# A change to a kernel

A Trainium2 kernel in raw Bass. Each change is traced through the code before it is run; then its result is given, and at the end why.

## The inputs

From the reference program:

~~~python
kernel_name = 'mk_flamingo_gated_d1_seqx_r8_35eb1a'
~~~

The reference program's inputs, by name, type and shape:

~~~text
x: float32 [32, 128, 128]
ctx_1024: float32 [32, 128, 128]
g_xattn: float32 [1]
g_ffn: float32 [1]
L0_ffn_in_proj_w: float32 [384, 128]
L0_ffn_in_proj_b: float32 [384]
L0_ffn_out_proj_w: float32 [128, 128]
L0_ffn_out_proj_b: float32 [128]
L0_ffn_gate_w: float32 [8, 128]
L0_ffn_gate_b: float32 [8]
L0_ffn_expert_w: float32 [8, 128, 128]
L0_ffn_expert_b: float32 [8, 128]
L0_ffn_ln1_w: float32 [128]
L0_ffn_ln1_b: float32 [128]
L0_ffn_ln2_w: float32 [128]
L0_ffn_ln2_b: float32 [128]
~~~

## The kernel

This version passes the check below. Parts that the changes do not touch are left out, as marked.

~~~python
from contextlib import ExitStack
import numpy as np
import concourse.bass as bass
from concourse import mybir
ALU = mybir.AluOpType
ACT = mybir.ActivationFunctionType
AX_X = mybir.AxisListType.X
F32 = mybir.dt.float32
BF16 = mybir.dt.bfloat16
P = 128
B = 32
H = 16
D = P // H
HS = H // 2
NE = 8
HALF = NE // 2
G = 2
W = G * P
GROUPS = B // G
TILES = G * 4
HEADS = 4
# ... lines 22 to 26 left out
STACK = SLOTS + 1
LAG = 13
AV_LAG = LAG + 2
# ... lines 30 to 38 stand in the diff
DRAIN = LAST_TILE + 1
DRAINS = 8
WHOLE = PAIRED // 4 - 2
# ... lines 42 to 44 left out
SCALE = float(D) ** -0.5
EPS = 1e-5
MASKED = -1e30
def gated_block_kernel(nc, x, ctx_in, g_x, g_f, wq_t, wk_t, wv_t, wo_t, bq, bk, bv, bo,
# ... lines 49 to 51 left out
    with es:
        def sb(name, shape, dt=F32):
            return es.enter_context(nc.sbuf_tensor(name, shape, dt))
        def sem(name):
            return es.enter_context(nc.semaphore(name))
        idf = sb("idf", [P, P])
# ... lines 58 to 71 left out
        x_all = sb("x_all", [P, B, P]); c_all = sb("c_all", [P, B, P])
        xn2_all = sb("xn2_all", [P, B, P]); att_all = c_all
        qk = [sb(f"qk{i}", [P, HS, 2, W], BF16) for i in range(RING)]
        krow = sb("krow", [P, W], BF16)
        qrow = [sb(f"qrow{i}", [P, W], BF16) for i in range(2)]
        vaug = [sb(f"vaug{i}", [P, G, H, 48]) for i in range(RING)]
# ... lines 78 to 81 left out
        txr = sb("txr", [P, 2 * W])
        r32 = sb("r32", [P, 2 * W])
        part = [sb(f"part{i}", [P, 2 * PARTS, W], BF16) for i in range(2)]
        nm = [sb(f"nm{i}", [P, H]) for i in range(2)]
        mr = [sb(f"mr{i}", [P, H]) for i in range(2)]
        mst = [[sb(f"mst{y}{i}", [P, P], BF16) for i in range(2)] for y in range(2)]
# ... lines 88 to 94 stand in the diff
        st_bank = [ps(f"st_bank{i}", [P, 512]) for i in range(2)]
        u_bank = [ps(f"u_bank{i}", [P, 512]) for i in range(2)]
        t_bank = ps("t_bank", [P, 512])
        m_bank = ps("m_bank", [P, 512])
        m_bank_b = m_bank[:, :].bitcast(BF16)
        c_idf = sem("identity_loaded"); c_idb = sem("small_identity_loaded"); c_gates = sem("gates_loaded")
        c_tanh = sem("tanh_ready"); c_half = sem("exponent_set"); c_two = sem("expert_bias_zeroed")
        c_mst = sem("max_stacks_set"); c_low = [sem(f"lower_set{i}") for i in range(RING)]; c_val = [sem(f"value_columns_set{i}") for i in range(RING)]
        c_late = sem("later_constants_loaded"); c_l2 = sem("last_norm_gated"); c_w = sem("weights_permuted")
        c_zero = sem("rows_zeroed"); c_mz = sem("max_stacks_zeroed"); c_rows = sem("constant_rows_set"); c_krow = sem("constant_rows_stacked")
        x_in = [sem(f"x_loaded{i}") for i in range(AHEAD)]
        stat = sem("stats"); rstd_s = sem("rstd_steps"); ln = sem("ln_applied"); ln2 = sem("ln_second_applied"); perm = sem("context_permuted")
        rope = sem("rope_steps"); vx = sem("x_values"); vy = sem("y_values")
        tr = sem("transposed"); txr_s = sem("y_inputs_t_copied"); proj = sem("y_qk_projected")
        vproj = sem("y_v_projected"); h0_s = sem("high_parts"); r_s = sem("rests_of_high")
        h1_s = sem("middle_parts"); h2_s = sem("low_parts")
        stk = [sem(f"stacks_written{i}") for i in range(RING)]; sc = sem("scores"); mx = sem("maxima")
# ... lines 112 to 118 stand in the diff
        def in_y(u):
            return GROUPS <= u < UNITS
        def is_seq(q):
            return 0 <= q < SEQS
# ... lines 123 to 128 stand in the diff
        def one(t, q):
            return t[:, q % B, :]
        def stacked(u):
            return 16 * STACK * (u // RING + 1)
        def high_parts(u):
            return u + 1 if u < GROUPS else 2 * (u + 1) - GROUPS
        def rows_done(u):
            return (u + 1) * G if u < GROUPS else GROUPS * G + u - GROUPS + 1
        def row(sp, dst, src, semaphore):
            n = src.shape[0]
            sp.dma_start(dst, src.rearrange("(o n) -> o n", o=1).broadcast_to([dst.shape[0], n])
                         ).then_inc(semaphore, 16)
        def value_columns(engine, i):
            engine.memset(vaug[i][:, :, :, :], 0.0).then_inc(c_low[i], 1)
            engine.wait_ge(c_low[i], 1)
            engine.memset(vaug[i][:, :, :, 16 + D:17 + D], 1.0).then_inc(c_val[i], 1)
        def load_one(queue, u, dst, src):
            queue.dma_start(pair(dst, u), pair(src.rearrange("b s d -> s b d"), u)).then_inc(x_in[u % AHEAD], 16)
# ... lines 147 to 151 left out
        def later_constants(sp, first, end):
# ... lines 153 to 157 left out
            for i in range(first, end):
# ... lines 159 to 167 left out
                elif i == LATER - 1:
                    sp.dma_start(ebs[NE:G * NE, P:W], exp_b).then_inc(c_late, 16)
# ... lines 170 to 183 left out
            return qk[(q // G) % RING][SLOTS:P:8, :, 0, (q % G) * P:(q % G + 1) * P]
        def transposed_bank(m):
# ... lines 186 to 194 stand in the diff
                if 0 <= u < UNITS:
                    if u >= RING:
                        sp.wait_ge(st, (u - RING + 1) * TILES)
                    sp.dma_start(qk[u % RING][SLOTS:P:8, :, 0, :], qrow[in_y(u)][:, :]).then_inc(stk[u % RING], 16)
                    sp.wait_ge(h0_s, high_parts(u))
# ... lines 200 to 205 left out
                if AHEAD <= s + 7 < GROUPS:
# ... lines 207 to 212 left out
            sp.wait_ge(mts_s, SEQS)
            sp.wait_ge(mrow[q % 2], 16 * (q // 2))
            sp.dma_start(max_row(q), mts[q % 2][:, :]).then_inc(mrow[q % 2], 16)
        def pool_attention(pool, early):
            def deviation(u):
                pool.wait_ge(stat, (u + 1) * 4)
                if u >= 2:
                    pool.wait_ge(ln, rows_done(u - 2))
                by = 1.0 / SCALE ** 2 if in_x(u) else 1.0
                pool.tensor_scalar(ve[u % 2][:, :], mv[u % 2][:, :, 1], by, EPS * by,
                                   ALU.mult, ALU.add).then_inc(rstd_s, 1)
                pool.wait_ge(rstd_s, u * 2 + 1)
                pool.tensor_tensor(rstd[u % 2][:, :], ve[u % 2][:, :], mhalf[:, :], ALU.pow).then_inc(rstd_s, 1)
            def second_row(u):
                pool.wait_ge(rstd_s, u * 2 + 2)
                pool.tensor_scalar(one(xn2_all, u * G + 1), one(x_all, u * G + 1), mv[u % 2][:, 1, 0:1],
                                   rstd[u % 2][:, 1:2], ALU.subtract, ALU.mult).then_inc(ln2, 1)
# ... lines 230 to 235 left out
            def rotate(u, step):
# ... lines 237 to 255 left out
            def add_attention_bias(u):
                pool.wait_ge(tr, u + 1)
                pool.tensor_tensor(pair(xn2_all, u), pair(xn2_all, u), bob[:, :].unsqueeze(1).broadcast_to([P, G, P]),
                                   ALU.add).then_inc(biased, 1)
            def middle_part(u):
                pool.wait_ge(r_s, high_parts(u))
                pool.tensor_scalar(part[u % 2][:, 1:2 * PARTS:PARTS, :], r32[:, :].rearrange("c (o t) -> c o t", o=2), 1.0, 0.0,
                                   ALU.mult, ALU.add).then_inc(h1_s, 1)
            def low_part(u):
                pool.wait_ge(h1_s, u + 1)
                pool.tensor_tensor(part[u % 2][:, 2:2 * PARTS:PARTS, :], r32[:, :].rearrange("c (o t) -> c o t", o=2),
                                   part[u % 2][:, 1:2 * PARTS:PARTS, :], ALU.subtract).then_inc(h2_s, 1)
            def max_split(q):
                b = q % 2
                to = mst[q >= B][b][:, :].rearrange("q (half p hs) -> q half p hs", half=2, hs=HS)
# ... lines 271 to 275 left out
                pool.tensor_scalar(to[:, :, 0, :], whole, 1.0, 0.0, ALU.mult, ALU.add).then_inc(ms, 1)
                pool.wait_ge(ms, 4 * q + 1)
                pool.tensor_tensor(rest, whole, to[:, :, 0, :], ALU.subtract).then_inc(ms, 1)
                pool.wait_ge(ms, 4 * q + 2)
# ... lines 280 to 288 stand in the diff
                    pool.wait_ge(c_late, 16 * LATER)
# ... lines 290 to 321 stand in the diff
        def pe_attention(pe, early):
            def transpose_inputs(u):
                if in_x(u):
                    pe.wait_ge(ln, (u + 1) * G)
                    pe.wait_ge(perm, u + 1)
                    srcs = [xp[u % 2][:, 0, :], xp[u % 2][:, 1, :], cp[u % 2][:, 0, :], cp[u % 2][:, 1, :]]
# ... lines 328 to 337 stand in the diff
            def project(u):
                pe.wait_ge(txr_s, u - GROUPS + 1)
# ... lines 340 to 348 stand in the diff
                rows = slice(64 * half, 64 * half + 64)
                outs = slice(64 * block, 64 * block + 64)
                to = bank[outs, :].rearrange("p (j k) -> p j k", j=HEADS)[:, :, outs]
                pe.matmul(to, idb[rows, rows], mask[rows, rows].unsqueeze(1).broadcast_to([64, HEADS, 64]),
                          start=True, stop=False, skip_group_check=True)
            def product(bank, n, j, keys_first, quarters):
                u, t = divmod(n, TILES)
# ... lines 356 to 362 left out
                for outs in (slice(0, 64), slice(64, P)) if quarters else (slice(0, P),):
                    ins = pe.matmul(to[outs, :], fixed[:, outs], moving,
                                    start=not masked, stop=True, skip_group_check=masked)
                return ins
            def scores(n, m):
# ... lines 368 to 387 left out
                for j in range(HEADS):
                    if n is not None:
                        ins = product(s_bank[n % 2], n, j, False, quarters)
                        if j == HEADS - 1:
                            ins.then_inc(sc, 1)
                    if m is not None:
                        ins = product(st_bank[m % 2], m, j, True, quarters)
                        if j == HEADS - 1:
                            ins.then_inc(st, 1)
            def scores_of_two(m):
# ... lines 398 to 406 left out
                for j in range(HEADS):
                    for half in range(2):
                        ins = product(transposed_bank(m + half), m + half, j, True, True)
                        if j == HEADS - 1:
                            ins.then_inc(st, 1)
            def av(m):
                u, t = divmod(m, TILES)
                b, r, half = t // 4, (t % 4) // 2, t % 2
                pe.wait_ge(ex, m + 1)
                if t == 0:
                    if in_y(u):
                        pe.wait_ge(vy, u - GROUPS + 1)
# ... lines 419 to 425 stand in the diff
                    ins = pe.matmul(u_bank[b][32 * j:32 * j + 32, r * P:(r + 1) * P], v, pt[m % 4][:, j, :],
                                    start=half == 0, stop=half == 1, skip_group_check=True)
                ins.then_inc(av_s, 1)
            def transpose_max(q):
# ... lines 430 to 438 stand in the diff
                    ins = pe.transpose(u_bank[q % 2][:, W + r * P:W + (r + 1) * P], us[q % 2][:, r * P:(r + 1) * P],
                                       idf[:, :])
                ins.then_inc(ut, 1)
            for n in range(FIRST_SLOT, DRAIN):
                s, t = divmod(n, TILES)
                if n == 0:
                    pe.wait_ge(c_krow, 16 * RING)
                    pe.wait_ge(c_idb, 16)
# ... lines 447 to 482 stand in the diff
                if m - 2 < LAST_TILE:
                    av(m - 2)
                    av(m - 1)
        def act_attention(act, early):
            def high_part(u):
                if in_x(u):
                    act.wait_ge(tr, u + 1)
                else:
                    act.wait_ge(proj, u - GROUPS + 1)
                if u >= 2:
                    act.wait_ge(stk[(u - 2) % RING], stacked(u - 2))
                if in_x(u):
                    act.activation(part[u % 2][:, 0:2 * PARTS:PARTS, :],
                                   t_bank[:, :].rearrange("c (o t) -> c o t", o=2), ACT.Copy).then_inc(h0_s, 1)
                else:
                    for o, bias in enumerate((bqsc, bks)):
                        act.activation(part[u % 2][:, PARTS * o, :], t_bank[:, o * W:(o + 1) * W], ACT.Identity,
                                       bias=bias[:, :]).then_inc(h0_s, 1)
            def copy_inputs_t(u):
                act.wait_ge(tr, u + 1)
                if u > GROUPS:
                    act.wait_ge(vproj, u - GROUPS)
                act.activation(txr[:, :], t_bank[:, :], ACT.Copy).then_inc(txr_s, 1)
            def values(u):
                act.wait_ge(x_in[u % AHEAD], 32 * (u // AHEAD + 1))
                if u >= RING:
                    act.wait_ge(av_s, (u - RING + 1) * TILES)
                else:
                    act.wait_ge(c_val[u], 1)
                act.activation(vaug[u % RING][:, :, :, 16:16 + D],
                               pair(c_all, u).rearrange("k b (h d) -> k b h d", d=D), ACT.Copy).then_inc(vx, 1)
# ... lines 514 to 519 left out
            def copy_max(q):
# ... lines 521 to 523 left out
                act.activation(mts[q % 2][:, :], m_bank_b[:, 0:P], ACT.Copy).then_inc(mts_s, 1)
                act.wait_ge(mts_s, q + 1)
                act.dma_start(max_row(q), mts[q % 2][:, :]).then_inc(mrow[q % 2], 16)
            def copy_u(q):
                act.wait_ge(av_s, 4 * q + 4)
                if q >= 2:
                    act.wait_ge(ut, q - 1)
                act.activation(us[q % 2][:, :], u_bank[q % 2][:, 0:W], ACT.Copy).then_inc(ucopy, 1)
            for n in range(FIRST_SLOT, DRAIN):
                s, t = divmod(n, TILES)
                if s == LATE_STEP and t == TILES - 1:
                    act.wait_ge(c_late, 16 * LATER)
                    for dst, src, by in ((wqp, wq, SCALE), (wkp, wk, 1.0)):
                        act.activation(dst[:, :].rearrange("i (half d hs) -> i half d hs", half=2, hs=HS),
                                       src[:, :].rearrange("i (d hs half) -> i half d hs", half=2, hs=HS),
# ... lines 539 to 564 stand in the diff
                if m < LAST_TILE:
                    exp(m)
                    exp(m + 1)
                early(n)
        def dve_attention(dve, early):
            def statistics(u):
                if in_x(u):
                    dve.wait_ge(x_in[u % AHEAD], 32 * (u // AHEAD + 1))
                else:
                    dve.wait_ge(res, (u - GROUPS + 1) * G)
                if u >= 2:
                    dve.wait_ge(ln, rows_done(u - 2))
                if in_y(u - 2):
                    dve.wait_ge(ln2, u - 2 - GROUPS + 1)
                for b in range(G):
                    dve.bn_stats(stats[u % 2][:, b, :], one(x_all, u * G + b)).then_inc(stat, 1)
# ... lines 581 to 583 left out
            def normalised(u):
                dve.wait_ge(rstd_s, u * 2 + 2)
                if u >= 2:
                    dve.wait_ge(tr, u - 1)
                for b in range(G):
                    dve.tensor_scalar(xp[u % 2][:, b, :].rearrange("q (x hs) -> q x hs", hs=HS),
                                      one(x_all, u * G + b).rearrange("q (hs x) -> q x hs", hs=HS),
                                      mv[u % 2][:, b, 0:1], rstd[u % 2][:, b:b + 1],
                                      ALU.subtract, ALU.mult).then_inc(ln, 1)
            def first_row(u):
                dve.wait_ge(rstd_s, u * 2 + 2)
                dve.tensor_scalar(one(xn2_all, u * G), one(x_all, u * G), mv[u % 2][:, 0, 0:1],
                                  rstd[u % 2][:, 0:1], ALU.subtract, ALU.mult).then_inc(ln, 1)
            def rest_of_high(u):
                dve.wait_ge(h0_s, high_parts(u))
                if u >= 1:
                    dve.wait_ge(h2_s, u)
                if in_x(u):
                    dve.tensor_tensor(r32[:, :].rearrange("c (o t) -> c o t", o=2),
                                      t_bank[:, :].rearrange("c (o t) -> c o t", o=2),
                                      part[u % 2][:, 0:2 * PARTS:PARTS, :], ALU.subtract).then_inc(r_s, 1)
                else:
                    for o, bias in enumerate((bqsc, bks)):
                        dve.scalar_tensor_tensor(out=r32[:, o * W:(o + 1) * W], in0=t_bank[:, o * W:(o + 1) * W],
                                                 scalar=bias[:, 0:1], in1=part[u % 2][:, PARTS * o, :],
# ... lines 609 to 617 stand in the diff
                q, t = divmod(n, 4)
                r, half = t // 2, t % 2
                dve.wait_ge(sc, n + 1)
                if t == 0 and q >= 2:
                    dve.wait_ge(ms, 4 * (q - 2) + 4)
                first = HS * half + HEADS * r
# ... lines 624 to 645 stand in the diff
                dve.tensor_copy(mts[q % 2][:, :], m_bank_b[:, 0:P]).then_inc(mts_s, 1)
            def copy_u(q):
                dve.wait_ge(av_s, 4 * q + 4)
                dve.wait_ge(ut, q - 1)
                dve.tensor_copy(us[q % 2][:, :], u_bank[q % 2][:, 0:W]).then_inc(ucopy, 1)
            for n in range(FIRST_SLOT, DRAIN):
                s, t = divmod(n, TILES)
                if n == TILES:
                    dve.wait_ge(c_tanh, 1)
                if s == LATE_STEP + 2 and t == 0:
                    dve.wait_ge(c_late, 16 * LATER)
# ... lines 657 to 670 stand in the diff
                    value_columns(dve, 0)
                if n == FIRST_SLOT + TILES + 2:
# ... lines 673 to 687 stand in the diff
                if n == 4 * WHOLE + U_NORM:
                    normalise(WHOLE)
                if d == 0:
                    copy_max(SEQS - 1)
                early(n)
                if d % 2 == 0:
                    copy_u(WHOLE + 1 + d // 2)
                else:
                    normalise(WHOLE + 1 + d // 2)
        def rstd_of(pool, v_in, v_eps, r_out, semaphore, k):
            pool.tensor_scalar(v_eps, v_in, 1.0, EPS, ALU.mult, ALU.add).then_inc(semaphore, 1)
# ... lines 699 to 716 left out
        z_ot = sem("z_att_transposed"); z_otc = sem("z_att_t_copied")
# ... lines 718 to 724 left out
        H1 = 1 + 2 * G
# ... lines 726 to 734 left out
        def logit_columns(g):
            first = 0 if g else W
# ... lines 737 to 751 left out
        def z_pe(pe):
            def transpose_att(g, gc):
                i = gc % 2
                pe.wait_ge(norm, B + (g + 1) * G)
# ... lines 756 to 761 stand in the diff
                    ins = pe.transpose(t_bank[:, b * P:(b + 1) * P], one(att_all, g * G + b), idf[:, :])
                ins.then_inc(z_ot, 1)
            def project(g, gc):
# ... lines 765 to 771 stand in the diff
                    dst = m_bank[:, b * P:(b + 1) * P]
                    ins = pe.matmul(dst, zo_t[i][:, b * P:(b + 1) * P], wo[:, :], start=True, stop=True)
                ins.then_inc(z_proj, 1)
            def transpose_n(g, gc):
# ... lines 776 to 781 stand in the diff
                for b in range(G):
                    ins = pe.transpose(t_bank[:, b * P:(b + 1) * P], zn[i][:, b, :], idf[:, :])
                ins.then_inc(z_nt, 1)
            def logits(g, gc):
                i = gc % 2
                pe.wait_ge(z_x1c, g + 1)
                if gc == 1:
                    pe.wait_ge(norm, SEQS - 1)
                if gc >= 1:
                    pe.wait_ge(z_gate, (g - 1) * GATE + 1)
                    pe.wait_ge(z_gtc, g)
                for b in range(G):
                    ins = pe.matmul(logit_columns(g)[:, b * NE:(b + 1) * NE], zx1t[i][:, b * P:(b + 1) * P], gwt[:, :],
                                    start=True, stop=True)
                ins.then_inc(z_lg, 1)
            def experts(g, gc, k):
# ... lines 798 to 805 left out
                for b in range(G):
                    ins = pe.matmul(e_bank[b][k][:, :], zx1t[i][:, b * P:(b + 1) * P],
# ... lines 808 to 815 left out
            def gated_sum(g, gc):
# ... lines 817 to 825 left out
                for e in range(HALF // 2):
                    ins = pe.matmul(dst.rearrange("q (b d) -> q b d", b=G), idf[:, :], zyp[:, :, e, :],
# ... lines 828 to 838 left out
            def body(s, c):
# ... lines 840 to 851 left out
                if in_z(c, 0):
                    project(s, c)
                if in_z(c, 1):
# ... lines 855 to 872 stand in the diff
                if n == DRAIN + 7:
                    experts(0, 0, 1)
                    transpose_att(2, 2)
                    gates_t(0, 0)
            def steps():
                project(2, 2)
                logits(1, 1)
# ... lines 880 to 882 left out
        def z_act(act):
            def copy_att(g, gc):
# ... lines 885 to 888 left out
                act.activation(zo_t[i][:, :], t_bank[:, 0:W], ACT.Copy).then_inc(z_otc, 1)
            def copy_x1(g, gc):
                i = gc % 2
                act.wait_ge(z_nt, g + 1)
                if gc >= 2:
                    act.wait_ge(z_y[1], g - 1)
                act.activation(zx1t[i][:, :], t_bank[:, 0:W], ACT.Identity, bias=l1bc[:, :],
                               scale=l1wc[:, :]).then_inc(z_x1c, 1)
# ... lines 897 to 903 left out
            def gates_exp(g, gc):
                act.wait_ge(z_gate, g * GATE + 2)
                for b in range(G):
                    ins = act.activation(zp[:, b, :], zl[:, b, :], ACT.Exp, bias=zm[:, b:b + 1])
                ins.then_inc(z_exp, 1)
# ... lines 909 to 914 left out
            def gate_experts(g, gc):
# ... lines 916 to 920 left out
                for b in range(G):
                    for e in range(HALF):
                        ins = act.activation(zyg[:, b, e, :], e_bank[b][1][:, e * P:(e + 1) * P], ACT.Copy,
                                             scale=zg[i][:, b, HALF + e:HALF + e + 1])
                ins.then_inc(z_yg, 1)
            def gate_last_experts(g, gc):
# ... lines 927 to 930 left out
                for e in range(HALF):
                    for b in range(G):
                        ins = act.activation(zyg[:, b, e, :], e_bank[b][1][:, e * P:(e + 1) * P], ACT.Copy,
                                             scale=zg[i][:, b, HALF + e:HALF + e + 1])
                    ins.then_inc(z_yg, 1)
            def body(s, c):
                if in_z(c, 2):
                    gates_exp(s - 2, c - 2)
# ... lines 939 to 946 left out
                if in_z(c, 1):
                    copy_x1(s - 1, c - 1)
# ... lines 949 to 963 stand in the diff
                    copy_gates(0, 0)
                    gate_experts(0, 0)
# ... lines 966 to 975 left out
        def z_dve(dve):
            def attention_sum(g, gc):
                i = gc % 2
                dve.wait_ge(z_proj, g + 1)
                dve.wait_ge(biased, g + 1)
                dve.tensor_tensor(zh[i][:, :, :], m_bank[:, 0:W].rearrange("q (b d) -> q b d", b=G),
                                  zpair(xn2_all, g), ALU.add).then_inc(z_h, 1)
                dve.wait_ge(z_h, g * H1 + 1)
                for b in range(G):
                    dve.bn_stats(zst[i][:, b, :], zh[i][:, b, :]).then_inc(z_h, 1)
                dve.wait_ge(z_h, g * H1 + 1 + G)
                for b in range(G):
                    dve.bn_aggr(zmv[i][:, b, :], zst[i][:, b, :]).then_inc(z_h, 1)
            def normalise1(g, gc):
                i = gc % 2
                dve.wait_ge(z_rs, (g + 1) * 2)
                if gc >= 2:
                    dve.wait_ge(z_nt, g - 1)
                    dve.wait_ge(z_x1, (g - 2) * 2 + 1)
                for b in range(G):
                    dve.tensor_scalar(zn[i][:, b, :], zh[i][:, b, :], zmv[i][:, b, 0:1], zrs[i][:, b:b + 1],
                                      ALU.subtract, ALU.mult).then_inc(z_n, 1)
# ... lines 998 to 1076 left out
            def body(s, c):
# ... lines 1078 to 1083 left out
                if in_z(c, 1):
                    normalise1(s - 1, c - 1)
                if in_z(c, 2):
                    experts(s - 2, c - 2)
                if in_z(c, 0):
                    attention_sum(s, c)
                if in_z(c, 3):
                    all_experts(s - 3, c - 3)
                    if s - 3 == LAST - 1:
                        weigh(LAST - 1)
                    if s - 3 == LAST:
                        close(LAST - 1)
# ... lines 1096 to 1111 stand in the diff
            def steps():
                attention_sum(2, 2)
                z_steps(body)
            return early, steps
        def z_pool(pool):
            def x1(g, gc):
                i = gc % 2
                pool.wait_ge(z_n, (g + 1) * G)
                pool.tensor_tensor(zw[:, :, :], zn[i][:, :, :], l1w[:, :].unsqueeze(1).broadcast_to([P, G, P]),
                                   ALU.mult).then_inc(z_x1, 1)
                pool.wait_ge(z_x1, g * 2 + 1)
                if gc >= 2:
                    pool.wait_ge(z_acc, (g - 2) * ACC + G)
                pool.tensor_tensor(zx1[i][:, :, :], zw[:, :, :], l1b[:, :].unsqueeze(1).broadcast_to([P, G, P]),
                                   ALU.add).then_inc(z_x1, 1)
# ... lines 1127 to 1138 left out
            def factor1(g, gc):
                i = gc % 2
                pool.wait_ge(z_h, (g + 1) * H1)
                if gc >= 2:
                    pool.wait_ge(z_n, (g - 1) * G)
                rstd_of(pool, zmv[i][:, :, 1], zve[i][:, :], zrs[i][:, :], z_rs, g * 2)
# ... lines 1145 to 1154 left out
            def body(s, c):
# ... lines 1156 to 1163 left out
                if in_z(c, 0):
                    factor1(s, c)
                if in_z(c, 3) and s - 3 < LAST:
                    factor2(s - 3, c - 3)
            def early(n):
                if n == DRAIN - 18:
                    for t in (l2w, l2b):
                        pool.tensor_scalar(t[:, :], t[:, :], tg[:, 1:2], 0.0, ALU.mult, ALU.add).then_inc(c_l2, 1)
                    pool.wait_ge(c_l2, 2)
                g = n - DRAIN + 17
# ... lines 1174 to 1186 stand in the diff
                z_steps(body)
            return early, steps
# ... lines 1189 to 1192 left out
        def _(sp):
            load_one(sp, 0, x_all, x)
            sp.dma_start(idf[:, :], ident).then_inc(c_idf, 16)
            load_one(sp, 1, x_all, x)
# ... lines 1197 to 1286 left out
~~~

## The check

Each version is built for the chip and then run in the instruction-level simulator with its race detector on. The run must end, and the outputs must be finite and agree with the reference within bounds. A version can fail by a data race, a semaphore race, a deadlock, NaN or inf, wrong values, a read of memory that it has not written, or a refusal by the build. The simulator fills memory that was never written with NaN and refuses most reads of bytes that still belong to an earlier tile.

## Change 1, to the kernel above

~~~diff
--- before.py
+++ after.py
@@ -30,9 +30,12 @@
 U_COPY = AV_LAG + 4
 U_TURN = U_COPY + 1
 U_NORM = U_COPY + 2
-U_ADD = U_COPY + 3
+PAIR_TURN = TILES + AV_LAG + 2
+PAIR_NORM = PAIR_TURN + 1
+PAIR_ADD = PAIR_TURN + 2
 UNITS = 2 * GROUPS
 SEQS = UNITS * G
+APART = SEQS - 6
 LAST_TILE = UNITS * TILES
 FIRST_SLOT = -3 * TILES
 PAIRED = LAST_TILE + 1 - LAG
@@ -88,7 +91,7 @@
         mts = [sb(f"mts{i}", [P, P], BF16) for i in range(2)]
         pt = [sb(f"pt{i}", [P, HEADS, P]) for i in range(4)]
         us = [sb(f"us{i}", [P, W]) for i in range(2)]
-        rec = [sb(f"rec{i}", [P, H]) for i in range(2)]; ao = [sb(f"ao{i}", [P, P]) for i in range(2)]
+        rec = [sb(f"rec{i}", [P, H]) for i in range(2)]; ao = [sb(f"ao{i}", [P, G, P]) for i in range(2)]; recs = sb("recs", [P, G * H])
         def ps(name, shape, dt=F32):
             return es.enter_context(nc.psum_tensor(name, shape, dt))
         s_bank = [ps(f"s_bank{i}", [P, 512]) for i in range(2)]
@@ -112,7 +115,7 @@
         ms = sem("max_split_steps"); mt = sem("max_transposed"); mts_s = sem("max_t_copied")
         mrow = [sem(f"max_rows_written{b}") for b in range(2)]
         st = sem("scores_t"); ex = sem("exponentials"); av_s = sem("av")
-        ucopy = sem("u_copied"); ut = sem("u_transposed"); rec_s = sem("reciprocal"); norm = sem("normalised")
+        ucopy = sem("u_copied"); ut = sem("u_transposed"); rec_s = sem("reciprocal"); recs_s = sem("pair_reciprocals"); norm = sem("normalised")
         res = sem("x_residual_added"); biased = sem("attention_bias_added")
         def in_x(u):
             return 0 <= u < GROUPS
@@ -123,6 +126,9 @@
         def seq_at(n, delay):
             q, r = divmod(n - delay, 4)
             return q if r == 0 and is_seq(q) else None
+        def turned_unit(n, delay):
+            v, r = divmod(n - delay, TILES)
+            return v if r == 0 and 0 <= v < APART // G else None
         def pair(t, u):
             g = u % GROUPS
             return t[:, g * G:(g + 1) * G, :]
@@ -186,9 +192,9 @@
             if m < PAIRED:
                 return st_bank[m % 2]
             return (s_bank, st_bank)[(m - PAIRED) // 2 % 2][m % 2]
-        def seq_between(n, delay):
+        def seq_between(n, delay, first):
             q = seq_at(n, delay)
-            return q if q is not None and q <= WHOLE else None
+            return q if q is not None and first <= q <= WHOLE else None
         def sp_attention(sp):
             for s in range(FIRST_SLOT // TILES, UNITS):
                 u = s + 2
@@ -280,9 +286,9 @@
                 pool.tensor_scalar(to[:, :, 1, :], rest, 1.0, 0.0, ALU.mult, ALU.add).then_inc(ms, 1)
                 pool.wait_ge(ms, 4 * q + 3)
                 pool.tensor_tensor(to[:, :, 2, :], rest, to[:, :, 1, :], ALU.subtract).then_inc(ms, 1)
-            def add_residual(q):
-                pool.wait_ge(norm, q + 1)
-                pool.tensor_tensor(one(x_all, q), one(x_all, q), ao[q % 2][:, :], ALU.add).then_inc(res, 1)
+            def add_residual(v):
+                pool.wait_ge(norm, (v + 1) * G)
+                pool.tensor_tensor(pair(x_all, v), pair(x_all, v), ao[v % 2][:, :, :], ALU.add).then_inc(res, G)
             for n in range(FIRST_SLOT, DRAIN):
                 s, t = divmod(n, TILES)
                 if s == LATE_STEP + 1 and t == 0:
@@ -290,32 +296,33 @@
                 q = seq_at(n, 4)
                 if q is not None:
                     max_split(q)
-                q = seq_at(n, U_ADD)
-                if q is not None and q < B:
-                    add_residual(q)
-                if in_y(s + 3):
+                v = turned_unit(n, PAIR_ADD)
+                if v is not None and in_x(v):
+                    add_residual(v)
+                if 0 <= s + 1 < UNITS:
+                    if t == 0:
+                        middle_part(s + 1)
                     if t == 1:
-                        second_row(s + 3)
-                        rotate(s + 3, 0)
-                    if t == 2:
-                        rotate(s + 3, 1)
-                        rotate(s + 3, 2)
-                if 0 <= s + 2 < UNITS:
-                    if t == (4 if in_x(s + 2) else 5):
-                        middle_part(s + 2)
-                    if t == (5 if in_x(s + 2) else 6):
-                        low_part(s + 2)
-                if in_y(s + 2) and t == 3:
-                    add_attention_bias(s + 2)
-                if in_y(s + 3) and t == 5:
-                    rotate(s + 3, 3)
-                if in_y(s + 4) and t == 7:
-                    deviation(s + 4)
+                        low_part(s + 1)
                 if in_x(s + 3):
                     if t == 5:
                         deviation(s + 3)
                     if t == 6:
                         permute_context(s + 3)
+                if in_y(s + 4) and t == 5:
+                    deviation(s + 4)
+                if in_y(s + 3):
+                    if t == 2:
+                        second_row(s + 3)
+                    if t == 3:
+                        rotate(s + 3, 0)
+                    if t == 5:
+                        rotate(s + 3, 1)
+                        rotate(s + 3, 2)
+                    if t == 6:
+                        rotate(s + 3, 3)
+                if in_y(s + 2) and t == 7:
+                    add_attention_bias(s + 2)
                 early(n)
             for n in range(DRAIN, DRAIN + DRAINS):
                 early(n)
@@ -328,10 +335,10 @@
                 else:
                     pe.wait_ge(rope, (u - GROUPS + 1) * 4)
                     srcs = [xr[:, 0, :], xr[:, 1, :], one(xn2_all, u * G), one(xn2_all, u * G + 1)]
-                if u > GROUPS:
-                    pe.wait_ge(vy, u - GROUPS)
-                elif u >= 1:
+                if u >= 1:
                     pe.wait_ge(r_s, high_parts(u - 1))
+                if u >= 5:
+                    pe.wait_ge(norm, (u - 4) * G)
                 for i, a in enumerate(srcs):
                     ins = pe.transpose(t_bank[:, i * P:(i + 1) * P], a, idf[:, :])
                 ins.then_inc(tr, 1)
@@ -340,9 +347,9 @@
                 pe.matmul(t_bank[:, 0:W], wqp[:, :], txr[:, 0:W], start=True, stop=True)
                 pe.matmul(t_bank[:, W:2 * W], wkp[:, :], txr[:, 0:W], start=True, stop=True).then_inc(proj, 1)
             def project_v(u):
-                pe.wait_ge(r_s, high_parts(u))
-                for b in range(G):
-                    ins = pe.matmul(t_bank[:, b * P:(b + 1) * P], txr[:, (G + b) * P:(G + b + 1) * P], wv[:, :],
+                pe.wait_ge(mts_s, (u - 2) * G)
+                for b in range(G):
+                    ins = pe.matmul(m_bank[:, W + b * P:W + (b + 1) * P], txr[:, (G + b) * P:(G + b + 1) * P], wv[:, :],
                                     start=True, stop=True)
                 ins.then_inc(vproj, 1)
             def triangle(bank, mask, block, half):
@@ -419,7 +426,11 @@
                     else:
                         pe.wait_ge(vx, u + 1)
                 if t % 4 == 0 and m >= TILES:
-                    pe.wait_ge(norm, m // 4 - 1)
+                    q = m // 4 - G
+                    if q < APART:
+                        pe.wait_ge(ucopy, q + 1)
+                    else:
+                        pe.wait_ge(norm, q + 1)
                 for j in range(HEADS):
                     h = 2 * (HEADS * r + j) + half
                     v = vaug[u % RING][:, b, h, 16 * (1 - half):16 * (1 - half) + 32]
@@ -430,9 +441,20 @@
                 pe.wait_ge(ms, 4 * q + 4)
                 if q >= 1:
                     pe.wait_ge(mts_s, q)
-                if q >= SEQS - 2:
-                    pe.wait_ge(z_h, (q - SEQS + 2) * H1 + 1)
+                if SEQS - 3 <= q < SEQS - 1:
+                    pe.wait_ge(z_h, (q - SEQS + 3) * H1 + 1)
+                if q % G == 1 and in_y((q + 3) // G):
+                    pe.wait_ge(vy, (q + 3) // G - GROUPS + 1)
                 pe.transpose(m_bank_b[:, 0:P], mst[q >= B][q % 2][:, :], idb[:, :]).then_inc(mt, 1)
+            def transpose_pair(v):
+                pe.wait_ge(ucopy, (v + 1) * G)
+                pe.wait_ge(r_s, high_parts(min(v + 4, UNITS - 1)))
+                if v == APART // G - 1:
+                    pe.wait_ge(z_otc, 2)
+                for b in range(G):
+                    for r in range(2):
+                        ins = pe.transpose(t_bank[:, b * W + r * P:b * W + (r + 1) * P], us[b][:, r * P:(r + 1) * P], idf[:, :])
+                    ins.then_inc(ut, 1)
             def transpose_u(q):
                 pe.wait_ge(ucopy, q + 1)
                 for r in range(2):
@@ -447,36 +469,35 @@
                 if s == LATE_STEP + 2 and t == 0:
                     pe.wait_ge(c_late, 16 * LATER)
                     pe.wait_ge(c_w, 3)
-                q = seq_at(n, 6)
-                if q is not None:
-                    transpose_max(q)
                 tile_n = n if 0 <= n < LAST_TILE else None
                 tile_m = n - LAG if 0 <= n - LAG < LAST_TILE else None
                 if tile_n is not None or tile_m is not None:
                     scores(tile_n, tile_m)
                 if 0 <= n - AV_LAG < LAST_TILE:
                     av(n - AV_LAG)
-                q = seq_between(n, U_TURN)
+                v = turned_unit(n, PAIR_TURN)
+                if v is not None:
+                    transpose_pair(v)
+                q = seq_between(n, U_TURN, APART)
                 if q is not None:
                     transpose_u(q)
-                if in_x(s + 2) and t == 1:
+                if (in_x(s + 2) and t == 5) or (in_y(s + 2) and t == 4):
                     transpose_inputs(s + 2)
-                if in_y(s + 2):
-                    if t == 0:
-                        transpose_inputs(s + 2)
-                    if t == 2:
-                        project(s + 2)
-                    if t == 5:
-                        project_v(s + 2)
+                if in_y(s + 2) and t == 5:
+                    project(s + 2)
+                    project_v(s + 2)
+                q = seq_at(n, 5)
+                if q is not None:
+                    transpose_max(q)
                 early(n)
             for d in range(DRAINS):
                 n, m = DRAIN + d, PAIRED + 2 * d
                 if m < LAST_TILE:
                     scores_of_two(m)
+                if n == 4 * WHOLE + U_TURN:
+                    transpose_u(WHOLE)
                 if d == 0:
                     transpose_max(SEQS - 1)
-                if n == 4 * WHOLE + U_TURN:
-                    transpose_u(WHOLE)
                 early(n)
                 if d % 2 == 1:
                     transpose_u(WHOLE + 1 + d // 2)
@@ -539,26 +560,25 @@
                                        ACT.Copy, scale=by).then_inc(c_w, 1)
                     act.activation(bqsc[:, :], bqs[:, :], ACT.Copy, scale=SCALE).then_inc(c_w, 1)
                     act.wait_ge(c_w, 3)
+                if in_x(s + 2) and t == 6:
+                    high_part(s + 2)
+                if in_y(s + 2) and t == 5:
+                    copy_inputs_t(s + 2)
                 q = seq_at(n, 6)
                 if q is not None:
                     copy_max(q)
                 if 0 <= n - LAG < LAST_TILE:
                     exp(n - LAG)
-                q = seq_between(n, U_COPY)
+                q = seq_between(n, U_COPY, 0)
                 if q is not None:
                     copy_u(q)
                 if in_x(s) and t == 4:
                     values(s)
-                if in_x(s + 2) and t == 2:
-                    high_part(s + 2)
-                if s + 2 == 0 and t == 4:
+                if s + 1 == 0 and t == 1:
                     act.wait_ge(h1_s, 1)
                     stack_parts(act, 0, 1)
-                if in_y(s + 2):
-                    if t == 1:
-                        copy_inputs_t(s + 2)
-                    if t == 3:
-                        high_part(s + 2)
+                if in_y(s + 2) and t == 6:
+                    high_part(s + 2)
                 early(n)
             for n in range(DRAIN, DRAIN + DRAINS):
                 m = PAIRED + 2 * (n - DRAIN)
@@ -609,9 +629,10 @@
                                                  op0=ALU.add, op1=ALU.subtract).then_inc(r_s, 1)
             def values(u):
                 dve.wait_ge(vproj, u - GROUPS + 1)
+                dve.wait_ge(mts_s, (u - 2) * G + 1)
                 dve.wait_ge(av_s, (u - RING + 1) * TILES)
                 dve.tensor_tensor(vaug[u % RING][:, :, :, 16:16 + D],
-                                  t_bank[:, 0:W].rearrange("k (b h d) -> k b h d", b=G, d=D),
+                                  m_bank[:, W:2 * W].rearrange("k (b h d) -> k b h d", b=G, d=D),
                                   bvb[:, :].rearrange("k (h d) -> k h d", d=D).unsqueeze(1)
                                   .broadcast_to([P, G, H, D]), ALU.add).then_inc(vy, 1)
             def maxima(n):
@@ -624,22 +645,32 @@
                 dve.tensor_reduce(nm[q % 2][:, first:first + HEADS],
                                   s_bank[n % 2][:, :].rearrange("q (j k) -> q j k", j=HEADS),
                                   AX_X, ALU.max, negate=True).then_inc(mx, 1)
+            def normalise_pair(v):
+                view = t_bank[:, :].rearrange("q (h w) -> q h w", w=16)
+                dve.wait_ge(ut, (v + 1) * G)
+                if v >= 1:
+                    dve.wait_ge(norm, v * G)
+                dve.reciprocal(recs[:, :], view[:, :, D]).then_inc(recs_s, 1)
+                dve.wait_ge(recs_s, v + 1)
+                rb = recs[:, :].unsqueeze(2).broadcast_to([P, G * H, D])
+                if in_y(v):
+                    dve.tensor_tensor(pair(att_all, v).rearrange("q b (h d) -> q (b h) d", d=D),
+                                      view[:, :, 0:D], rb, ALU.mult).then_inc(norm, G)
+                else:
+                    if v >= 2:
+                        dve.wait_ge(res, (v - 1) * G)
+                    dve.scalar_tensor_tensor(out=ao[v % 2][:, :, :].rearrange("q b (h d) -> q (b h) d", d=D),
+                                             in0=view[:, :, 0:D], scalar=tg[:, 0:1], in1=rb,
+                                             op0=ALU.mult, op1=ALU.mult).then_inc(norm, G)
             def normalise(q):
                 b = q % 2
                 view = u_bank[b][:, W:2 * W].rearrange("q (h w) -> q h w", w=16)
                 dve.wait_ge(ut, q + 1)
                 dve.reciprocal(rec[b][:, :], view[:, :, D]).then_inc(rec_s, 1)
-                dve.wait_ge(rec_s, q + 1)
+                dve.wait_ge(rec_s, q - APART + 1)
                 rb = rec[b][:, :].unsqueeze(2).broadcast_to([P, H, D])
-                if q >= B:
-                    dve.tensor_tensor(one(att_all, q).rearrange("q (h d) -> q h d", d=D),
-                                      view[:, :, 0:D], rb, ALU.mult).then_inc(norm, 1)
-                else:
-                    if q >= 2:
-                        dve.wait_ge(res, q - 1)
-                    dve.scalar_tensor_tensor(out=ao[b][:, :].rearrange("q (h d) -> q h d", d=D),
-                                             in0=view[:, :, 0:D], scalar=tg[:, 0:1], in1=rb,
-                                             op0=ALU.mult, op1=ALU.mult).then_inc(norm, 1)
+                dve.tensor_tensor(one(att_all, q).rearrange("q (h d) -> q h d", d=D),
+                                  view[:, :, 0:D], rb, ALU.mult).then_inc(norm, 1)
             def copy_max(q):
                 dve.wait_ge(mt, q + 1)
                 dve.wait_ge(mrow[q % 2], 16 * (q // 2))
@@ -657,14 +688,16 @@
                     dve.wait_ge(c_w, 3)
                 if 0 <= n < LAST_TILE:
                     maxima(n)
-                q = seq_between(n, U_NORM)
+                q = seq_between(n, U_NORM, APART)
                 if q is not None:
                     normalise(q)
-                if in_x(s + 2):
-                    if t == 0:
-                        normalised(s + 2)
-                    if t == 3:
-                        rest_of_high(s + 2)
+                v = turned_unit(n, PAIR_NORM)
+                if v is not None:
+                    normalise_pair(v)
+                if in_x(s + 2) and t == 0:
+                    normalised(s + 2)
+                if 0 <= s + 2 < UNITS and t == 7:
+                    rest_of_high(s + 2)
                 if in_x(s + 3) and t == 4:
                     statistics(s + 3)
                 if n == FIRST_SLOT + 5:
@@ -673,15 +706,12 @@
                     value_columns(dve, 1)
                 if n == FIRST_SLOT + 2 * TILES + 2:
                     value_columns(dve, 2)
-                if in_y(s + 4) and t == 5:
+                if in_y(s + 4) and t == 4:
                     statistics(s + 4)
+                if in_y(s + 1) and t == 0:
+                    values(s + 1)
                 if in_y(s + 3) and t == 1:
                     first_row(s + 3)
-                if in_y(s + 2):
-                    if t == 4:
-                        rest_of_high(s + 2)
-                    if t == 7:
-                        values(s + 2)
                 early(n)
             for d in range(DRAINS):
                 n = DRAIN + d
@@ -756,6 +786,9 @@
                 if gc == 0:
                     pe.wait_ge(vy, GROUPS)
                     pe.wait_ge(r_s, high_parts(UNITS - 1))
+                    pe.wait_ge(norm, APART - G)
+                if gc == 1:
+                    pe.wait_ge(z_otc, 1)
                 if gc >= 2:
                     pe.wait_ge(z_x1c, g - 1)
                 for b in range(G):
@@ -765,7 +798,7 @@
                 i = gc % 2
                 pe.wait_ge(z_otc, g + 1)
                 if gc <= 2:
-                    pe.wait_ge(mts_s, min(SEQS - 2 + gc, SEQS))
+                    pe.wait_ge(mts_s, SEQS - 3 + gc if gc < 2 else SEQS)
                 if gc >= 1:
                     pe.wait_ge(z_h, (g - 1) * H1 + 1)
                 for b in range(G):
@@ -776,6 +809,8 @@
                 i = gc % 2
                 pe.wait_ge(z_n, (g + 1) * G)
                 pe.wait_ge(z_otc, min(g + 2, GROUPS) if g != 1 else 2)
+                if gc == 0:
+                    pe.wait_ge(norm, APART)
                 if gc == 1:
                     pe.wait_ge(z_x1c, 1)
                     pe.wait_ge(z_gate, 1)
@@ -855,18 +890,18 @@
                     logits(s - 1, c - 1)
                     experts(s - 1, c - 1, 0)
             def early(n):
+                if n == DRAIN - 14:
+                    transpose_att(0, 0)
+                if n == DRAIN - 12:
+                    transpose_att(1, 1)
                 if n == DRAIN - 10:
-                    transpose_att(0, 0)
+                    project(0, 0)
                 if n == DRAIN - 6:
-                    project(0, 0)
-                if n == DRAIN - 5:
-                    transpose_att(1, 1)
+                    project(1, 1)
+                    transpose_n(0, 0)
+                if n == DRAIN - 4:
+                    logits(0, 0)
                 if n == DRAIN - 2:
-                    transpose_n(0, 0)
-                    project(1, 1)
-                if n == DRAIN:
-                    logits(0, 0)
-                if n == DRAIN + 2:
                     transpose_n(1, 1)
                 if n == DRAIN + 6:
                     experts(0, 0, 0)
@@ -949,15 +984,15 @@
                 if in_z(c, 2) and s - 2 < LAST:
                     gate_experts(s - 2, c - 2)
             def early(n):
-                if n == DRAIN - 9:
+                if n == DRAIN - 13:
                     copy_att(0, 0)
-                if n == DRAIN - 4:
+                if n == DRAIN - 11:
                     copy_att(1, 1)
+                if n == DRAIN - 5:
+                    copy_x1(0, 0)
+                if n == DRAIN - 2:
+                    gates_exp(0, 0)
                 if n == DRAIN - 1:
-                    copy_x1(0, 0)
-                if n == DRAIN + 2:
-                    gates_exp(0, 0)
-                if n == DRAIN + 3:
                     copy_x1(1, 1)
                 if n == DRAIN + 7:
                     copy_att(2, 2)
@@ -1096,16 +1131,16 @@
                         weigh(LAST)
                         close(LAST)
             def early(n):
+                if n == DRAIN - 9:
+                    attention_sum(0, 0)
+                if n == DRAIN - 7:
+                    normalise1(0, 0)
                 if n == DRAIN - 5:
-                    attention_sum(0, 0)
+                    attention_sum(1, 1)
                 if n == DRAIN - 3:
-                    normalise1(0, 0)
-                if n == DRAIN - 1:
-                    attention_sum(1, 1)
-                if n == DRAIN + 1:
                     shift_logits(0, 0)
                     normalise1(1, 1)
-                if n == DRAIN + 4:
+                if n == DRAIN:
                     gating(0, 0)
                 if n == DRAIN + 6:
                     experts(0, 0)
@@ -1174,13 +1209,13 @@
                 if 0 <= g < GROUPS:
                     pool.tensor_tensor(zpair(x_all, g), zpair(x_all, g), l2b[:, :].unsqueeze(1).broadcast_to([P, G, P]),
                                        ALU.add).then_inc(z_xb, 1)
+                if n == DRAIN - 8:
+                    factor1(0, 0)
+                if n == DRAIN - 6:
+                    x1(0, 0)
                 if n == DRAIN - 4:
-                    factor1(0, 0)
+                    factor1(1, 1)
                 if n == DRAIN - 2:
-                    x1(0, 0)
-                if n == DRAIN:
-                    factor1(1, 1)
-                if n == DRAIN + 2:
                     x1(1, 1)
             def steps():
                 factor1(2, 2)
~~~

### Trace

1. Hunks in order.
   - Constants: PAIR_TURN=25, PAIR_NORM=26, PAIR_ADD=27, APART=58; WHOLE stays 59, LAST_TILE 256, DRAIN 257.
   - `ao` becomes [P,G,P]; `recs` [P,32] and semaphore `recs_s` are new; `turned_unit` is new; `seq_between` gains `first`.
   - Pool: `add_residual` by pair with `then_inc(res, G)`; middle, low, rope and bias slots move.
   - PE: `transpose_inputs` waits change; `project_v` targets m_bank[W:2W]; `av` waits on `ucopy` below 58; `transpose_max` moves to 4q+5 with a `vy` wait; `transpose_pair` writes all of t_bank.
   - ACT: `high_part`, `copy_inputs_t` and `stack_parts` move.
   - DVE: `values` reads m_bank; `normalise_pair` is new; `normalise` only for q>=58.
   - Tail: `transpose_att`, `project`, `transpose_n` waits; early slots on four engines move forward.

2. Space and operands. `ao` grows by 1 KiB per partition and `recs` adds 128 bytes; the total cannot be formed. `recs` is written by `reciprocal` and read after `recs_s` v+1. `normalise_pair` has one PSUM input (t_bank) and the rest in SBUF, inside the one-PSUM-input limit of the Trainium skill's PSUM page. Shapes: 512 columns = 32 heads × 16; "q b (h d) -> q (b h) d" merges strides 128 and 8, which are contiguous across 16 heads.

3. Increments of 2: `then_inc(norm, G)` and `then_inc(res, G)`. The Trainium skill's overview says compute semaphores increment by 1. Does that refuse a value of 2? Nothing printed shows a refusal, and completion increments carry a value; this remains a small build risk. Counts agree: 29 pairs give norm=58, then six singles give 64; res reaches 32 and `statistics(31)` waits for 32.

4. us and ut. `transpose_pair` increments `ut` inside the b loop, so by 2 per pair. ACT `copy_u(2v+2)` at slot 8v+27 waits ut>=2v+1, met by the pair at 8v+25, which itself needs copies at 8v+19 and 8v+23. For v=28: copies at 243 and 247, turn at 249. Then q=58 copies at 251 (ut 57), turns at 252 and normalises at 253; `rec_s` q-APART+1 starts at 1. Counts hold.

5. u_bank. Tile m=8 waits ucopy 1; m=232 (q=56) waits ucopy 57; m=240 waits norm 59, from `normalise(58)` at 253, while that av is at 255. m=244 waits norm 60, from `normalise(59)` at DRAIN, before PE's d=1. Reads of the bank end before it is rewritten.

6. t_bank, middle trip. `transpose_pair(v)` at 8v+25 waits r_s of unit v+4, whose DVE subtraction is at 8v+23 and follows h0_s, so ACT's reads have ended too. `normalise_pair(v)` reads at 8v+26. `transpose_inputs(v+5)` comes at 8v+29 (x) or 8v+28 (y) and waits norm>=(v+1)*2. The next pair waits r_s of v+5. For y, `project` overwrites t_bank only after `txr_s`. The removed `vy` wait belonged to a t_bank read that `values` no longer makes.

7. t_bank, tail. Unit 31 waits pair 26; pair 27 (241) waits r_s of 31. `transpose_att(0,0)` at 243 waits norm 56, so pair 27 is consumed. Att 1 at 245 waits z_otc 1. Pair 28 at 249 waits z_otc 2, copied at ACT 246. `transpose_n(0,0)` at 251 waits norm 58. `transpose_n(1,1)` at 255 waits z_x1c 1 and z_gate 1. `transpose_att(2,2)` waits z_x1c 1 only; could it overwrite while `copy_x1(1,1)` (ACT 256) reads? PE's drain `av` calls wait on exponentials issued later on ACT, a strict FIFO, and att 2 is at DRAIN+7, after them.

8. m_bank, where a same-bank collision is the hazard. `project_v(u)` at 8(u-2)+5 waits mts_s (u-2)*2, so every earlier max has been copied. `transpose_max(2(u-2))` follows on PE. DVE `values(u)` waits mts_s (u-2)*2+1, so ACT's copy and that transpose are over. The odd `transpose_max` waits `vy` of (q+3)//2=u; u=16 gives q=29, u=31 gives q=59. No two engines meet there.

9. m_bank, tail. `project(0,0)` (247) waits mts_s 61, so q=60 (PE 245, ACT 246) is copied. `transpose_max(61)` at 249 waits z_h 1, from `attention_sum(0,0)` at 248. `project(1,1)` at 251 waits mts_s 62. `transpose_max(62)` at 253 waits z_h 6, from `attention_sum(1,1)` at 252. q=63 waits mts_s 63, and `project(2,2)` waits 64. Each handover is paired.

10. Deadlock over `values`: it waits av_s (u-RING+1)*8 at DVE slot 8(u-1). If RING were 3, that av would be at 8(u-1)+6 and `maxima` would be stuck behind it. RING is not printed. The old call sat one slot earlier, at 8(u-2)+7, with the same wait, and would have stuck likewise; that run ended, so RING is at least 4 and the needed av is at 8(u-2)+6. The new place is safe.

11. Other cycles. Middle part u: Pool 8(u-1), after DVE 8(u-2)+7. `rest_of_high(u)` waits h2_s u, from Pool 8(u-2)+1. ACT's `h1_s` 1 at slot -7 follows Pool's slot -8. `high_part(u)` needs stack u-2, whose low part is at 8(u-3)+1. `copy_inputs_t` precedes `project` on a different engine, and `project_v` needs the odd copy at 8(u-2)+2.

12. Pool rope: `rotate(u+1,0)` at t=3 now precedes PE's transpose of u at t=4. Rotate's body is left out; if it waits for `tr`, PE reaches t=4 without Pool's t=3 work, so it only delays. Deviations 15 and 16 share t=5 in order, as do the statistics at t=4, so rstd_s counts stay right. `add_attention_bias` still waits `tr`.

13. Tail chain: project 247, sum 248, factor1 249, normalise1 250, transpose_n 251, copy_x1 252, logits 253, shift 254, gates_exp 255, gating 257. Each consumer's slot follows its producer's. `logit_columns` is left out; the z_gate wait in `transpose_n(1,1)` fits t_bank, which logits enters after z_x1c 1.

14. `ao` reuse waits res (v-1)*2, from `add_residual(v-2)`. `recs` reuse waits norm v*G. Both reuses are ordered.

15. Weighing: no certain fault appears. The riskiest new access is `project_v`/`values` in m_bank beside the max transposes, closed by `dve.wait_ge(mts_s, (u - 2) * G + 1)` and the `vy` wait. Remaining doubt lies in the increments of 2 and the unprinted bodies. The forecast is a pass.

Verdict before the run: it passes the check (chance of passing: 77 in 100).

### Result

The version passed the check. It also gave the right result on a Trainium2 chip.

## Why change 1 passed

A near version failed with a data race:

~~~text
PsumBankConflict: PSUM bank conflict (core 0): PE WRITE(t_bank) and the earlier Activation READ(t_bank) both use PSUM bank 6, partitions 0-31, and nothing orders them: the earlier instruction is Activation instruction #501 and engine PE is only synchronized with Activation instructions through #498.
Prior Instruction I-10311 : ACT Activation wait:S[z_att_transposed]>=1 out=[dt.float32@z_att_t0_set:[[256, 128], [1, 256]]] in=[dt.float32@t_bank_set:[[512, 128], [1, 256]], 0, 1, 0] func=ActivationFunctionType.Copy  update:S[z_att_t_copied]++1
[cut]
~~~

From that version to this one:

~~~diff
--- before.py
+++ after.py
@@ -788,4 +788,6 @@
                     pe.wait_ge(r_s, high_parts(UNITS - 1))
                     pe.wait_ge(norm, APART - G)
+                if gc == 1:
+                    pe.wait_ge(z_otc, 1)
                 if gc >= 2:
                     pe.wait_ge(z_x1c, g - 1)
~~~

The weakest handover is t_bank between the first two attention transposes. PE `transpose_att(0, 0)` at `DRAIN - 14` writes columns 0:W, and ACT `copy_att(0, 0)` at `DRAIN - 13` reads them and raises `z_otc` to 1. PE `transpose_att(1, 1)` at `DRAIN - 12` then rewrites the same columns.

In the passing kernel `project(0, 0)` stood at `DRAIN - 6`, ahead of `transpose_att(1, 1)` at `DRAIN - 5` on PE, and its `pe.wait_ge(z_otc, g + 1)` ordered the rewrite. The change moves `project(0, 0)` to `DRAIN - 10`, after the second transpose, so that cover is lost. The new `if gc == 1: pe.wait_ge(z_otc, 1)` replaces it.

The near version differs by that wait alone. Its message gives ACT #501, a copy of `t_bank` into `z_att_t0_set` that increments `z_att_t_copied`: this is `copy_att(0, 0)`. PE was synchronized only through #498. The printed part of the message does not name the writing instruction; it is `transpose_att(1, 1)`, since the one added wait stands there at `gc == 1`, no other printed PE write to `t_bank` comes between it and `transpose_att(0, 0)`, and `project(0, 0)` waits on `z_otc` before later PE writes.

The rule is in the message, and the Trainium skill's PSUM page agrees: a PE write and an ACT read of one bank and quadrant must be ordered. No chip run of the near version is shown.

The trace in hindsight. Step 7 decided it: "Att 1 at 245 waits z_otc 1" is the line whose absence made the near version race, though the step did not note that the reordering of `project(0, 0)` created the need. Step 15 ranked the m_bank sharing as riskiest; steps 8 and 9 close that correctly. Step 10 infers RING from the old call, step 12 leaves the body of `rotate` open, and step 13 rests on a partly hidden `logit_columns`. The pass settles step 3's doubt about increments of 2 for the build, and the chip run gave the right result with them.

To carry over. When a change reorders calls on one engine, list which later PSUM writes relied on a wait inside a call that used to come first, and check that each such write still comes after a wait on that engine, its own or one in an earlier call, that covers the other engine's read of that bank.
